# A change to a kernel

A Trainium2 kernel in Tile for eight cores. Each change is traced through the code before it is run; then its result is given, and at the end why.

## The inputs

From the reference program:

~~~python
kernel_name = 'mk_prb_d1_jaxref_r8_e028c8'
~~~

The reference program's inputs, by name, type and shape, before any split over the cores:

~~~text
L0_attn_x: bfloat16 [2, 1024, 128]
L0_attn_W: bfloat16 [128, 256]
L0_attn_b: bfloat16 [256]
L0_attn_gamma: bfloat16 [128]
L0_attn_beta: bfloat16 [128]
L0_ffn_g1: bfloat16 [128]
L0_ffn_g2: bfloat16 [128]
L0_ffn_w_down: bfloat16 [128, 64]
L0_ffn_wq: bfloat16 [64, 64]
L0_ffn_wk: bfloat16 [64, 64]
L0_ffn_wv: bfloat16 [64, 64]
L0_ffn_w_up: bfloat16 [64, 128]
L0_ffn_router_w: bfloat16 [128, 8]
L0_ffn_w1: bfloat16 [8, 128, 256]
L0_ffn_w2: bfloat16 [8, 256, 128]
L0_ffn_w3: bfloat16 [8, 128, 256]
~~~

## The kernel

This version passes the check below.

~~~python
import math
import numpy as np
import ml_dtypes
import concourse.bass as bass
from concourse import mybir
from concourse.replica_groups import get_dma_mask_from_physical
from concourse.libnrt import PhysicalAddress, logical_to_physical_core_id
DT = mybir.dt
ALU = mybir.AluOpType
ACTF = mybir.ActivationFunctionType
AX = mybir.AxisListType
F32, F32R, BF, FH = DT.float32, DT.float32r, DT.bfloat16, DT.float16
S, D, L, H, E, FF = 1024, 128, 64, 16, 8, 256
OFF = 68.0
NS = 32
BIG = 3.0e38
def input_shard_spec():
    return {"L0_attn_x": ("core_a", None, None)}
def _consts():
    bf = ml_dtypes.bfloat16
    p = np.arange(128)
    c0 = (1.0 + 1e-5) ** -0.5
    cen = (np.eye(128) - 1.0 / 128) * c0
    rowmask = (p[:, None] // 16 == np.arange(8)[None, :]).astype(np.float32)
    sel = np.zeros((128, 128), np.float32)
    for h in range(16):
        for e in range(2):
            for d in range(4):
                sel[4 * h + d, 8 * h + 4 * e + d] = 1
    pos = np.arange(S, dtype=np.float32)
    inv = (1.0 / np.float32(10000.0) ** (np.arange(0, 4, 2, dtype=np.float32) / np.float32(4))).astype(np.float32)
    ang = (pos[:, None] * inv[None, :]).astype(np.float32).astype(np.float64)
    co, si = np.cos(ang), np.sin(ang)
    tab = np.stack([co[:, 0], co[:, 0], co[:, 1], co[:, 1], -si[:, 0], si[:, 0], -si[:, 1], si[:, 1]], -1)
    tabk = tab.reshape(8, 128, 8).transpose(1, 0, 2).reshape(128, 64)
    f32c = np.concatenate([cen, rowmask, tabk, np.eye(128)], 1).astype(np.float32)
    hfc = np.eye(128).astype(np.float16).view(bf)
    bfc = np.concatenate([np.eye(128).astype(bf), sel.astype(bf), hfc], 1)
    jf, jb = [], []
    k = np.arange(128)
    i32 = np.arange(32)
    for j in range(4):
        own = tab.reshape(256, 4, 8)[:, j].reshape(2, 128, 8).transpose(1, 0, 2).reshape(128, 16) * 0.5
        m01 = np.where(k[:, None] <= 4 * i32[None, :] + j, BIG, 0.0)
        jf.append(np.concatenate([own, m01], 1))
        smask = np.where(np.arange(512)[None, :] <= 4 * p[:, None] + j, 0.0, -1e30)
        jb.append(smask)
    return f32c, bfc, np.stack(jf).astype(np.float32), np.stack(jb).astype(bf)
def kernel(tc, ins, outs):
    nc = tc.nc
    Pool, PE, DVE, ACT = mybir.EngineType.Pool, mybir.EngineType.PE, mybir.EngineType.DVE, mybir.EngineType.Activation
    V, A, G, T, Y = nc.vector, nc.scalar, nc.gpsimd, nc.tensor, nc.sync
    f32c_n, bfc_n, jf_n, jb_n = _consts()
    f32c_d = nc.inline_tensor(f32c_n, name="c_f32")
    bfc_d = nc.inline_tensor(bfc_n, name="c_bf")
    jf_d = nc.inline_tensor(jf_n, name="c_jf")
    jb_d = nc.inline_tensor(jb_n, name="c_jb")
    x = ins["L0_attn_x"]
    out = outs[0]
    g = lambda n: ins["L0_ffn_" + n]
    a_ = lambda n: ins["L0_attn_" + n]
    with tc.sbuf_pool(name="sb", bufs=1) as sb, tc.sbuf_pool(name="pp", bufs=5) as pp, \
            tc.psum_pool(name="ps", bufs=2) as ps:
        def st(shape, dt=F32, name=None):
            return sb.tile(shape, dt, name=name)
        def psS(dt=F32):
            return ps.tile([128, 1024 if dt == F32 else 2048], dt, name="psS" + str(dt), tag="S")
        def psM(dt=F32):
            return ps.tile([128, 512 if dt == F32 else 1024], dt, name="psM" + str(dt), tag="M")
        every = st([128, 2, 2, 4, 128], BF, "every")
        mine = [st([128, 128], BF, "mine%d" % u) for u in range(2)]
        xt = st([128, 8, 128], BF, "xt")
        xo = st([128, 2, 128], BF, "xo")
        fc = st([128, 328], F32, "fc")
        bc = st([128, 384], BF, "bc")
        jf = st([128, 48], F32, "jf")
        jb = st([128, 512], BF, "jb")
        wd = st([128, 64], BF, "wd")
        g1 = st([128, 1], BF, "g1")
        g2 = st([128, 1], BF, "g2")
        wraw = st([64, 3, 64], BF, "wraw")
        gw = st([128, 256], BF, "gw")
        bcol = st([128, 2], BF, "bcol")
        gam = st([128, 128], BF, "gam")
        bet = st([128, 128], BF, "bet")
        wup = st([64, 128], BF, "wup")
        rw = st([128, 8], BF, "rw")
        w1 = st([128, E, FF], BF, "w1")
        w3 = st([128, E, FF], BF, "w3")
        w2 = st([128, E, 2, 128], BF, "w2")
        xv = x[0].rearrange("(c p) d -> p c d", p=128)
        pid_g = G.partition_id()
        j_g = pid_g % 4
        G.dma_start(out=xo[:], in_=x[0].rearrange("(c p j) d -> p c j d", p=128, j=4)[:, :, bass.ds(j_g, 1), :].rearrange("p c o d -> p c (o d)"))
        G.dma_start(out=jf[:], in_=jf_d[bass.ds(j_g, 1)].rearrange("o p f -> p (o f)"))
        G.dma_start(out=jb[:], in_=jb_d[bass.ds(j_g, 1)].rearrange("o p f -> p (o f)"))
        warm = st([128, 512], BF, "warm")
        onesf = st([128, 1], F32, "onesf")
        dmy = st([128, 1], F32, "dmy")
        V.memset(onesf[:], 1.0)
        A.activation(dmy[:], onesf[:], ACTF.Exp)
        Y.dma_start(out=wd[:], in_=g("w_down")[:, :])
        Y.dma_start(out=g1[:], in_=g("g1").rearrange("(p o) -> p o", o=1))
        Y.dma_start(out=xt[:, 0:4, :], in_=xv[:, 0:4, :])
        Y.dma_start(out=fc[:], in_=f32c_d[:, :])
        for n, w in ((0, "wk"), (1, "wq")):
            Y.dma_start(out=wraw[:, n, :], in_=g(w)[:, :])
        A.dma_start(out=bc[:], in_=bfc_d[:, :])
        A.dma_start(out=wraw[:, 2, :], in_=g("wv")[:, :])
        A.dma_start(out=xt[:, 4:8, :], in_=xv[:, 4:8, :])
        j_v = V.partition_id() % 4
        cen = fc[:, 0:128]
        rmask = fc[:, 128:136]
        tabk = fc[:, 136:200].rearrange("p (c f) -> p c f", c=8)
        idf = fc[:, 200:328]
        hc = bc[:, 256:384].bitcast(FH)
        idb = bc[:, 0:128]
        sel = bc[0:64, 128:256]
        tabq = jf[:, 0:16].rearrange("p (c f) -> p c f", c=2)
        m01 = jf[:, 16:48]
        vaug = st([128, 8, 16, 36], F32R, "vaug")
        kslot = st([128, 8, 16, 16], FH, "kslot")
        qslot = st([128, 2, 16, 16], FH, "qslot")
        mhalf = st([128, 10, 1], F32, "mhalf")
        def rsq(o_, i_, eps):
            n = i_.free_size()
            V.tensor_scalar(out=o_, in0=i_, scalar1=eps, scalar2=None, op0=ALU.add)
            G.tensor_tensor(out=o_, in0=o_, in1=mhalf[:, 0:n, :] if len(o_.shape) == 3 else mhalf[:, 0:n, 0], op=ALU.pow)
        st6 = st([128, 10, 6], F32, "st6")
        mv = st([128, 10, 2], F32, "mv")
        r2 = st([128, 10, 1], F32, "r2")
        rr = st([128, 10, 1], F32, "rr")
        xT = st([128, 10, 128], BF, "xT")
        src = lambda c: xo[:, c, :] if c < 2 else xt[:, c - 2, :]
        def stats(c0, c1):
            for c in range(c0, c1):
                V.bn_stats(out=st6[:, c, :], in_=src(c))
                V.bn_aggr(out=mv[:, c, :], in_=st6[:, c, :])
        def x_transpose(c0, c1, eng):
            pt = psM(BF)
            for c in range(c0, c1):
                T.transpose(pt[:, (c - c0) * 128:(c - c0 + 1) * 128], src(c), idb)
            o_, i_ = xT[:, c0:c1, :], pt[:, 0:128 * (c1 - c0)].rearrange("p (c t) -> p c t", t=128)
            (A.copy(o_, i_) if eng is A else V.tensor_copy(o_, i_))
        wdf = st([128, 64], F32, "wdf")
        wcat = st([64, 5, 64], BF, "wcat")
        g1f = st([128, 1], F32, "g1f")
        wdh = st([64, 128], FH, "wdh")
        wdl = st([64, 128], FH, "wdl")
        whi = st([128, 5, 64], FH, "whi")
        wlo = st([128, 5, 64], FH, "wlo")
        def rope_mul(psk, pss, tb, n, nm):
            kA = st([128, n, 16, 4], F32, nm + "A")
            kB = st([128, n, 16, 4], F32, nm + "B")
            bcst = lambda ap: ap.unsqueeze(2).to_broadcast([128, n, 16, 4])
            V.tensor_tensor(out=kA[:], in0=psk, in1=bcst(tb[:, :, 0:4]), op=ALU.mult)
            V.tensor_tensor(out=kB[:], in0=pss, in1=bcst(tb[:, :, 4:8]), op=ALU.mult)
            return kA, kB
        def rope_add(ab):
            V.tensor_tensor(out=ab[0][:], in0=ab[0][:], in1=ab[1][:], op=ALU.add)
            return ab[0]
        tk = st([128, 8, 8], F32, "tk")
        tq = st([128, 2, 8], F32, "tq")
        KT = st([128, 2, 1024], FH, "KT")
        def kv_mm(c0, c1, alloc):
            pk = alloc()
            n = c1 - c0
            pkv = pk[:, 0:256 * n].rearrange("p (c f) -> p c f", c=n)
            for c in range(c0, c1):
                o_ = pkv[:, c - c0, 0:192].rearrange("p (s f) -> p s f", s=3)
                T.matmul(o_, lhsT=xT[:, 2 + c, :], rhs=whi[:, 0::2, :], start=True, stop=False)
                T.matmul(o_, lhsT=xT[:, 2 + c, :], rhs=wlo[:, 0::2, :], start=False, stop=True)
            return pkv[:, :, 0:192].rearrange("p c (s h d) -> p c s h d", s=3, h=16)
        def k_mul(pkv, c0, c1):
            n = c1 - c0
            V.tensor_tensor(out=tk[:, c0:c1], in0=tabk[:, c0:c1], in1=r2[:, 2 + c0:2 + c1].to_broadcast([128, n, 8]), op=ALU.mult)
            return rope_mul(pkv[:, :, 0], pkv[:, :, 1], tk[:, c0:c1, :], n, "k%d" % c0), c0, c1
        def k_hi(kk):
            ab, c0, c1 = kk
            n = c1 - c0
            rk = rope_add(ab)
            ks_ = kslot[:, c0:c1].rearrange("p c h s -> p (c h) s")
            rk_ = rk[:].rearrange("p c h d -> p (c h) d")
            A.copy(ks_[:, :, 0:8].rearrange("p x (t d) -> p x t d", t=2), rk_.unsqueeze(2).to_broadcast([128, n * 16, 2, 4]))
            return ks_, rk_
        def k_lo(kk):
            ks_, rk_ = kk
            V.tensor_tensor(out=ks_[:, :, 8:12], in0=rk_, in1=ks_[:, :, 0:4], op=ALU.subtract)
        def k_trans(c0, c1):
            n = c1 - c0
            pt = psM(FH)
            for gg in range(2):
                for u in range(n):
                    T.transpose(pt[:, (gg * n + u) * 128:(gg * n + u + 1) * 128],
                                kslot[:, c0 + u, 8 * gg:8 * gg + 8, :].rearrange("p h s -> p (h s)"), hc)
            A.copy(KT[:, :, c0 * 128:c1 * 128], pt[:, 0:256 * n].rearrange("p (a t) -> p a t", a=2))
        def v_part(pkv, c0, c1):
            n = c1 - c0
            rv = st([128, n, 16, 4], F32, "rv%d" % c0)
            V.tensor_tensor(out=rv[:], in0=pkv[:, :, 2], in1=r2[:, 2 + c0:2 + c1, :].unsqueeze(3).to_broadcast([128, n, 16, 4]), op=ALU.mult)
            va = vaug[:, c0:c1].rearrange("p c h e -> p (c h) e")
            rv_ = rv[:].rearrange("p c h d -> p (c h) d")
            G.tensor_copy(va[:, :, 0:4], rv_)
            G.tensor_tensor(out=va[:, :, 4:8], in0=rv_, in1=va[:, :, 0:4].bitcast(F32), op=ALU.subtract)
        def q_mm(u):
            pq = psM()
            o_ = pq[:, 0:128].rearrange("p (s f) -> p s f", s=2)
            T.matmul(o_, lhsT=xT[:, u, :], rhs=whi[:, 1:4:2, :], start=True, stop=False)
            T.matmul(o_, lhsT=xT[:, u, :], rhs=wlo[:, 1:4:2, :], start=False, stop=True)
            return pq[:, 0:128].rearrange("p (c s h d) -> p c s h d", c=1, s=2, h=16)
        def q_hi(pqv, u):
            V.tensor_tensor(out=tq[:, u:u + 1], in0=tabq[:, u:u + 1], in1=r2[:, u:u + 1].to_broadcast([128, 1, 8]), op=ALU.mult)
            rq = rope_add(rope_mul(pqv[:, :, 0], pqv[:, :, 1], tq[:, u:u + 1], 1, "q%d" % u))
            qs_ = qslot[:, u]
            rq_ = rq[:, 0]
            A.copy(qs_.rearrange("p x (t d) -> p x t d", d=4)[:, :, 0:3:2, :], rq_.unsqueeze(2).to_broadcast([128, 16, 2, 4]))
            return qs_, rq_
        def q_lo(qq):
            qs_, rq_ = qq
            V.tensor_tensor(out=qs_[:, :, 4:8], in0=rq_, in1=qs_[:, :, 0:4], op=ALU.subtract)
        qT = st([128, 2, 2, 128], FH, "qT")
        def q_trans(u, evac=True):
            pts = []
            for gg in range(2):
                if gg == 0 or not evac:
                    pt = psM(FH)
                o_ = pt[:, gg * 128:(gg + 1) * 128]
                T.transpose(o_, qslot[:, u, 8 * gg:8 * gg + 8, :].rearrange("p h s -> p (h s)"), hc)
                pts.append(o_)
            if evac:
                A.copy(qT[:, u].rearrange("p a b -> p (a b)"), pt[:, 0:256])
            return pts
        qx = st([128, 2, 16, 128], FH, "qx")
        def q_expand(u, src_, heads, eng):
            for h in heads:
                if eng is V:
                    V.tensor_scalar(out=qx[:, u, h, :], in0=src_(h // 8), scalar1=rmask[:, h % 8:h % 8 + 1], scalar2=None, op0=ALU.mult)
                else:
                    A.activation(qx[:, u, h, :], src_(h // 8), ACTF.Copy, scale=rmask[:, h % 8:h % 8 + 1])
        ksd = st([128, 2, 8, NS], FH, "ksd")
        mxs = st([128, 2, 16], F32, "mxs")
        def sample_mm(u):
            p1 = psM()
            for gg in range(2):
                o_ = p1[:, gg * 8 * NS:(gg + 1) * 8 * NS]
                T.matmul(o_, lhsT=qT[:, u, gg, :], rhs=ksd[:, gg].rearrange("p h k -> p (h k)"), start=True, stop=(u == 1))
                if u == 0:
                    T.matmul(o_.rearrange("p (h k) -> p h k", h=8), lhsT=idb,
                             rhs=jb[:, 0:NS].unsqueeze(1).to_broadcast([128, 8, NS]), start=False, stop=True)
            return p1
        def sample_max(u, p1):
            V.tensor_reduce(out=mxs[:, u, :], in_=p1[:, 0:16 * NS].rearrange("p (h k) -> p h k", h=16), axis=AX.X, op=ALU.max)
            V.tensor_scalar(out=qslot[:, u, :, 12:13], in0=mxs[:, u, :].unsqueeze(2), scalar1=-1.0, scalar2=-OFF, op0=ALU.mult, op1=ALU.add)
        xn = st([128, 8, 128], BF, "xn")
        xnT = st([128, 1024], BF, "xnT")
        xno = st([128, 2, 128], F32, "xno")
        bh = st([128, 3], F32, "bh")
        th = st([128, 1024], F32, "th")
        gv = st([128, 1024], F32, "gv")
        tkk = st([128, 1024], F32, "tkk")
        ga = st([128, 1024], F32, "ga")
        gb = st([128, 1024], F32, "gb")
        hs = st([128, 1024], F32, "hs")
        ho = st([128, 256], F32, "ho")
        base = st([128, 2, 128], F32, "base")
        yy = st([128, 2, 128], F32, "yy")
        mvy = st([128, 2, 2], F32, "mvy")
        sty = st([128, 2, 6], F32, "sty")
        ry = st([128, 2, 1], F32, "ry")
        wup8 = st([128, 128], F32, "wup8")
        g2s = st([128, 1], F32, "g2s")
        wr = st([128, 8], F32, "wr")
        def fill():
            qe = lambda gg: qT[:, 0, gg, :]
            pk4 = kv_mm(4, 6, psM)
            k4 = k_hi(k_mul(pk4, 4, 6))
            yield
            v_part(pk4, 4, 6)
            k_lo(k4)
            k_trans(4, 6)
            pk6 = kv_mm(6, 8, psM)
            k6 = k_hi(k_mul(pk6, 6, 8))
            yield
            v_part(pk6, 6, 8)
            k_lo(k6)
            k_trans(6, 8)
            pq0 = q_mm(0)
            q0 = q_hi(pq0, 0)
            yield
            q_lo(q0)
            q_trans(0)
            xn_(0, 8)
            yield
            p1 = sample_mm(0)
            pt0 = psM(BF)
            for c in range(4):
                T.transpose(pt0[:, c * 128:(c + 1) * 128], xn[:, c, :], idb)
            yield
            sample_max(0, p1)
            V.tensor_copy(xnT[:, 0:512], pt0[:, 0:512])
            pt1 = psM(BF)
            for c in range(4):
                T.transpose(pt1[:, c * 128:(c + 1) * 128], xn[:, 4 + c, :], idb)
            yield
            V.tensor_copy(xnT[:, 512:1024], pt1[:, 0:512])
            q_trans(0)
            yield
            for k in range(2):
                sl_ = slice(k * 512, (k + 1) * 512)
                ph = psM()
                T.matmul(ph[:], lhsT=gw[:, 0:128], rhs=xnT[:, sl_], start=True, stop=True)
                A.activation(th[:, sl_], ph[:], ACTF.Tanh, scale=0.5, bias=bh[:, 0:1])
                G.tensor_scalar(out=th[:, sl_], in0=th[:, sl_], scalar1=0.5, scalar2=0.5, op0=ALU.mult, op1=ALU.add)
                q_expand(0, qe, range(8 * k, 8 * k + 4), V)
                yield
                pk_ = psM()
                T.matmul(pk_[:], lhsT=gw[:, 128:256], rhs=xnT[:, sl_], start=True, stop=True)
                A.activation(tkk[:, sl_], pk_[:], ACTF.Tanh, scale=0.5, bias=bh[:, 1:2])
                G.tensor_scalar(out=ga[:, sl_], in0=tkk[:, sl_], scalar1=-0.5, scalar2=0.5, op0=ALU.mult, op1=ALU.add)
                q_expand(0, qe, range(8 * k + 4, 8 * k + 8), V)
                yield
                V.scalar_tensor_tensor(out=gv[:, sl_], in0=ph[:], scalar=bh[:, 2:3], in1=th[:, sl_], op0=ALU.add, op1=ALU.max)
                yield
                for q in range(2):
                    sq = slice(k * 512 + q * 256, k * 512 + q * 256 + 256)
                    V.scalar_tensor_tensor(out=gb[:, sq], in0=ga[:, sq], scalar=-1.0, in1=gv[:, sq], op0=ALU.add, op1=ALU.mult)
                    V.tensor_tensor_scan(out=hs[:, sq], data0=ga[:, sq], data1=gb[:, sq],
                                         initial=0.0 if k + q == 0 else hs[:, sq.start - 1:sq.start], op0=ALU.mult, op1=ALU.add)
                    yield
            pt = psM()
            T.matmul(pt[:, 0:128], lhsT=sel, rhs=wup[:], start=True, stop=True)
            V.tensor_copy(wup8[:], pt[:, 0:128])
            V.tensor_copy(ho[:].unsqueeze(2), hs[:].rearrange("p (i j) -> p i j", j=4)[:, :, bass.ds(j_v, 1)])
            for c in range(2):
                V.tensor_scalar(out=xno[:, c, :], in0=xo[:, c, :], scalar1=mv[:, c, 0:1], scalar2=rr[:, c, :], op0=ALU.subtract, op1=ALU.mult)
            pt = psM()
            for u in range(2):
                T.transpose(pt[:, u * 128:(u + 1) * 128], ho[:, u * 128:(u + 1) * 128], idf)
            yield
            V.tensor_tensor(out=yy[:], in0=xno[:], in1=pt[:, 0:256].rearrange("p (u d) -> p u d", u=2), op=ALU.subtract)
            for u in range(2):
                V.bn_stats(out=sty[:, u, :], in_=yy[:, u, :])
            for u in range(2):
                V.bn_aggr(out=mvy[:, u, :], in_=sty[:, u, :])
            rsq(ry[:], mvy[:, :, 1:2], 1e-6)
            yield
            for u in range(2):
                V.tensor_scalar(out=base[:, u, :], in0=yy[:, u, :], scalar1=mvy[:, u, 0:1], scalar2=ry[:, u, :], op0=ALU.subtract, op1=ALU.mult)
            G.tensor_tensor(out=base[:], in0=base[:], in1=gam[:].unsqueeze(1).to_broadcast([128, 2, 128]), op=ALU.mult)
            G.tensor_tensor(out=base[:], in0=base[:], in1=bet[:].unsqueeze(1).to_broadcast([128, 2, 128]), op=ALU.add)
            G.tensor_tensor(out=base[:], in0=base[:], in1=xo[:], op=ALU.add)
            yield
        def xn_(c0, c1):
            for c in range(c0, c1):
                V.tensor_scalar(out=xn[:, c, :], in0=xt[:, c, :], scalar1=mv[:, 2 + c, 0:1], scalar2=rr[:, 2 + c, :], op0=ALU.subtract, op1=ALU.mult)
        HPM = {128: 4, 96: 4, 64: 8, 32: 8}
        def attention(u, fillers):
            i0 = 128 * u
            po = ps.tile([36, 4, 128], F32, name="po%d" % u, tag="O")
            todo = []
            nb = 4 * (u + 1)
            for b in range(nb):
                lo = max(0, 32 * b - i0)
                n = 128 - lo
                hp = HPM[n]
                for h0 in range(0, 8, hp):
                    todo.append((b, lo, n, hp, h0))
            N = len(todo)
            spt, Pt = {}, {}
            def S_(t):
                b, lo, n, hp, h0 = todo[t]
                spt[t] = s_ps = psS()
                for k in range(2):
                    ha = h0 + 8 * k
                    T.matmul(s_ps[:, k * 512:k * 512 + hp * n].rearrange("p (h i) -> p h i", h=hp),
                             lhsT=KT[:, ha // 8, b * 128:(b + 1) * 128],
                             rhs=qx[:, u, ha:ha + hp, lo:128], start=True, stop=True)
            def E_(t):
                b, lo, n, hp, h0 = todo[t]
                Pt[t] = P = pp.tile([128, 2, hp, n], F32R, name="P", tag="P")
                A.activation(P[:].rearrange("p a h i -> p a (h i)"),
                             spt[t][:].rearrange("p (a c) -> p a c", a=2)[:, :, 0:hp * n], ACTF.Exp)
                if 32 * b >= i0:
                    v = P[:, :, :, 0:32].rearrange("p a h i -> p (a h) i")
                    V.tensor_tensor(out=v, in0=v.bitcast(F32), in1=m01.unsqueeze(1).to_broadcast([128, 2 * hp, 32]), op=ALU.min)
            def PV_(t):
                b, lo, n, hp, h0 = todo[t]
                for k in range(2):
                    for hh in range(hp):
                        h = h0 + 8 * k + hh
                        gq, p_ = divmod(h, 4)
                        w0 = 36 * h - 9 * p_
                        T.matmul(po[:, gq, lo:128], lhsT=vaug[:, b].rearrange("p h e -> p (h e)")[:, w0:w0 + 36],
                                 rhs=Pt[t][:, k, hh, :], start=(b == 0 and h == 0), stop=(b == nb - 1 and h == 15), skip_group_check=True)
            for t in range(N + 2):
                if t < N:
                    S_(t)
                    E_(t)
                if t >= 2:
                    PV_(t - 2)
                if t >= 1:
                    for f in fillers:
                        next(f, None)
            return po
        xa = st([128, 2, 128], F32, "xa")
        xaT = st([128, 2, 128], F32, "xaT")
        ts = st([128, 2, 128], BF, "ts")
        tT = st([128, 2, 128], BF, "tT")
        ss = st([128, 2, 1], F32, "ss")
        r3 = st([128, 2, 1], F32, "r3")
        jnk = st([128, 2, 128], F32, "jnk")
        gate = st([128, 2, 8], F32, "gate")
        acc = st([128, 2, 128], F32, "acc")
        lg = st([128, 2, 8], F32, "lg")
        m8 = st([128, 2, 8], F32, "m8")
        nb_ = st([128, 2, 1], F32, "nb")
        gs = st([128, 2, 2], F32, "gs")
        oT = st([36, 2, 4, 128], F32, "oT")
        rl = st([128, 2, 16, 1], F32, "rl")
        on = st([128, 2, 16, 8], F32, "on")
        onT = st([128, 2, 128], F32, "onT")
        def chain(u, po):
            A.copy(oT[:, u], po[:])
            pt = psM()
            for gq in range(4):
                T.transpose(pt[:, gq * 36:(gq + 1) * 36], oT[:, u, gq, :], idf[0:36, 0:36])
            yield
            ptv = pt[:, 0:144].rearrange("p (h e) -> p h e", h=16)
            V.reciprocal(rl[:, u], ptv[:, :, 8:9])
            V.tensor_tensor(out=on[:, u], in0=ptv[:, :, 0:8], in1=rl[:, u].to_broadcast([128, 16, 8]), op=ALU.mult)
            pt2 = psM()
            T.transpose(pt2[:, 0:128], on[:, u].rearrange("p h e -> p (h e)"), idf)
            yield
            V.tensor_copy(onT[:, u], pt2[:, 0:128])
            pu = psM()
            T.matmul(pu[:, 0:128], lhsT=onT[:, u], rhs=wup8[:], start=True, stop=True)
            yield
            V.tensor_tensor(out=xa[:, u, :], in0=xno[:, u, :], in1=pu[:, 0:128], op=ALU.add)
            V.scalar_tensor_tensor(out=jnk[:, u, :], in0=xa[:, u, :], scalar=1.0, in1=xa[:, u, :], op0=ALU.mult, op1=ALU.mult, accum_out=ss[:, u, :])
            rsq(r3[:, u, :], ss[:, u, :], 128e-5)
            pt = psM()
            T.transpose(pt[:, 0:128], xa[:, u, :], idf)
            A.copy(xaT[:, u, :], pt[:, 0:128])
            yield
            V.tensor_scalar(out=ts[:, u, :], in0=xa[:, u, :], scalar1=r3[:, u, :], scalar2=None, op0=ALU.mult)
            ptt = psM(BF)
            T.transpose(ptt[:, 0:128], ts[:, u, :], idb)
            pl = psM()
            T.matmul(pl[:, 0:8], lhsT=xaT[:, u, :], rhs=wr[:], start=True, stop=True)
            V.tensor_scalar(out=tT[:, u, :], in0=ptt[:, 0:128], scalar1=g2s[:], scalar2=None, op0=ALU.mult)
            G.tensor_tensor(out=acc[:, u, :], in0=xa[:, u, :], in1=base[:, u, :], op=ALU.add)
            yield
            V.tensor_copy(lg[:, u, :], pl[:, 0:8])
            V.max(out=m8[:, u, :], in_=lg[:, u, :])
            V.tensor_scalar(out=nb_[:, u, :], in0=m8[:, u, 0:1], scalar1=m8[:, u, 1:2], scalar2=r3[:, u, :], op0=ALU.subtract, op1=ALU.mult)
            A.activation(nb_[:, u, :], nb_[:, u, :], ACTF.Tanh, scale=0.5)
            yield
            V.tensor_scalar(out=gs[:, u, 0:1], in0=nb_[:, u, :], scalar1=0.5, scalar2=0.5, op0=ALU.mult, op1=ALU.add)
            V.tensor_scalar(out=gs[:, u, 1:2], in0=nb_[:, u, :], scalar1=-0.5, scalar2=0.5, op0=ALU.mult, op1=ALU.add)
            V.tensor_scalar(out=gate[:, u, :], in0=lg[:, u, :], scalar1=m8[:, u, 0:1], scalar2=gs[:, u, 0:1], op0=ALU.is_equal, op1=ALU.mult)
            V.tensor_scalar(out=lg[:, u, :], in0=lg[:, u, :], scalar1=m8[:, u, 1:2], scalar2=gs[:, u, 1:2], op0=ALU.is_equal, op1=ALU.mult)
            V.tensor_tensor(out=gate[:, u, :], in0=gate[:, u, :], in1=lg[:, u, :], op=ALU.max)
            yield
        def moe(u, fillers):
            hid = {}
            def H_(i):
                ph2 = psS()
                phv = ph2[:].rearrange("p (e w f t) -> p e w f t", e=2, w=2, f=2)
                for q in range(2):
                    for wi, w in enumerate((w1, w3)):
                        for f in range(2):
                            T.matmul(phv[:, q, wi, f], lhsT=w[:, 2 * i + q, f * 128:(f + 1) * 128], rhs=tT[:, u, :], start=True, stop=True)
                pv = ph2[:].rearrange("p (e w c) -> p e w c", e=2, w=2)
                sl = pp.tile([128, 2, 256], BF, name="sl", tag="sl")
                A.activation(sl[:], pv[:, :, 0], ACTF.Silu)
                hid[i] = hd = pp.tile([128, 2, 2, 128], BF, name="hid", tag="hid")
                V.tensor_tensor(out=hd[:].rearrange("p e f t -> p e (f t)"), in0=sl[:], in1=pv[:, :, 1], op=ALU.mult)
            def Y_(i):
                py = ps.tile([128, 512], F32, name="py", tag="O")
                for q in range(2):
                    for f in range(2):
                        T.matmul(py[:, q * 128:(q + 1) * 128], lhsT=hid[i][:, q, f], rhs=w2[:, 2 * i + q, f, :], start=(f == 0), stop=(f == 1))
                for q in range(2):
                    e = 2 * i + q
                    V.scalar_tensor_tensor(out=mine[u][:] if e == E - 1 else acc[:, u, :], in0=py[:, q * 128:(q + 1) * 128],
                                           scalar=gate[:, u, e:e + 1], in1=acc[:, u, :], op0=ALU.mult, op1=ALU.add)
            for i in range(6):
                if i < 4:
                    H_(i)
                for f in fillers:
                    next(f, None)
                if i >= 2:
                    Y_(i - 2)
        with tc.manual_schedule(engines={PE, DVE, ACT, Pool}):
            V.memset(warm[:], 0.0)
            V.memset(vaug[:, 0:4, :, 9:36].bitcast(F32), 0.0)
            G.memset(mhalf[:], -0.5)
            G.memset(kslot[:, :, :, 12:16], 1.0)
            G.memset(qslot[:, :, :, 12:16], 0.0)
            pwm = ps.tile([128, 512], F32, name="pwm", tag="O")
            def heat(n):
                for k in range(n):
                    T.matmul(pwm[:], lhsT=warm[:, 0:128], rhs=warm[:], start=True, stop=True)
            def pw2(c0, c1):
                rsq(r2[:, c0:c1], mv[:, c0:c1, 1:2], 1e-10 / (1 + 1e-5))
            heat(7)
            V.tensor_copy(g1f[:], g1[:])
            V.tensor_scalar(out=wdf[:], in0=wd[:], scalar1=g1f[:], scalar2=None, op0=ALU.mult)
            pw = psM()
            T.matmul(pw[0:64, 0:128], lhsT=wdf[:], rhs=cen, start=True, stop=True)
            A.copy(wdh[:], pw[0:64, 0:128])
            stats(2, 3)
            pw2(2, 3)
            x_transpose(2, 6, A)
            V.tensor_tensor(out=wdl[:], in0=pw[0:64, 0:128], in1=wdh[:], op=ALU.subtract)
            V.tensor_copy(wcat[:, 0:2, :], wraw[:, 0:2, :])
            wsv = wcat[:, 2:4, :].rearrange("p m (a two) -> p (m a) two", two=2)
            wrv = wraw[:, 0:2, :].rearrange("p m (a two) -> p (m a) two", two=2)
            V.tensor_copy(wsv[:, :, 0:1], wrv[:, :, 1:2])
            V.tensor_copy(wsv[:, :, 1:2], wrv[:, :, 0:1])
            V.tensor_copy(wcat[:, 4, :], wraw[:, 2, :])
            heat(1)
            pw = psM()
            T.matmul(pw[:, 0:320], lhsT=wdh[:], rhs=wcat[:].rearrange("p a f -> p (a f)"), start=True, stop=False)
            T.matmul(pw[:, 0:320], lhsT=wdl[:], rhs=wcat[:].rearrange("p a f -> p (a f)"), start=False, stop=True)
            pwv = pw[:, 0:320].rearrange("p (a f) -> p a f", a=5)
            stats(0, 2)
            pw2(0, 2)
            A.copy(whi[:], pwv)
            x_transpose(0, 2, A)
            V.tensor_tensor(out=wlo[:], in0=pwv, in1=whi[:], op=ALU.subtract)
            stats(3, 6)
            pw2(3, 6)
            G.memset(vaug[:, 4:8, :, 9:36].bitcast(F32), 0.0)
            heat(3)
            pk0 = kv_mm(0, 1, psS)
            pq1 = q_mm(1)
            k0 = k_hi(k_mul(pk0, 0, 1))
            q1 = q_hi(pq1, 1)
            pk1 = kv_mm(1, 4, psS)
            k_lo(k0)
            k1 = k_mul(pk1, 1, 4)
            q_lo(q1)
            heat(3)
            k_trans(0, 1)
            q_trans(1)
            x_transpose(6, 10, A)
            k1 = k_hi(k1)
            V.tensor_copy(vaug[:, :, :, 8:9].rearrange("p c h o -> p (c h) o"), onesf[:].unsqueeze(2).to_broadcast([128, 128, 1]))
            heat(3)
            for gg in range(2):
                V.tensor_tensor(out=ksd[:, gg], in0=KT[:, gg, 0:NS].unsqueeze(1).to_broadcast([128, 8, NS]),
                                in1=rmask.unsqueeze(2).to_broadcast([128, 8, NS]), op=ALU.mult)
            p1 = sample_mm(1)
            k_lo(k1)
            k_trans(1, 4)
            heat(5)
            sample_max(1, p1)
            q1p = q_trans(1, False)
            heat(4)
            q_expand(1, lambda gg: q1p[gg], range(0, 4), V)
            q_expand(1, lambda gg: q1p[gg], range(8, 12), A)
            q_expand(1, lambda gg: q1p[gg], range(4, 8), V)
            q_expand(1, lambda gg: q1p[gg], range(12, 16), A)
            v_part(pk0, 0, 1)
            v_part(pk1, 1, 4)
            stats(6, 10)
            pw2(6, 10)
            rsq(rr[:], mv[:, :, 1:2], 1e-5)
            Y.dma_start(out=gw[:], in_=a_("W")[:, :])
            Y.dma_start(out=bcol[:], in_=a_("b").rearrange("(a p) -> p a", a=2))
            Y.dma_start(out=wup[:], in_=g("w_up")[:, :])
            Y.dma_start(out=rw[:], in_=g("router_w")[:, :])
            Y.dma_start(out=g2[:], in_=g("g2").rearrange("(p o) -> p o", o=1))
            Y.dma_start(out=gam[:], in_=a_("gamma")[:].partition_broadcast(128))
            Y.dma_start(out=bet[:], in_=a_("beta")[:].partition_broadcast(128))
            Y.dma_start(out=w1[:], in_=g("w1").rearrange("e d f -> d e f"))
            Y.dma_start(out=w3[:], in_=g("w3").rearrange("e d f -> d e f"))
            Y.dma_start(out=w2[:], in_=g("w2").rearrange("e (a p) d -> p e a d", p=128))
            G.memset(every[:].rearrange("p a b c d -> p (a b c d)").bitcast(F32), 0.0)
            V.tensor_scalar(out=bh[:, 0:2], in0=bcol[:], scalar1=0.5, scalar2=None, op0=ALU.mult)
            V.tensor_scalar(out=bh[:, 2:3], in0=bcol[:, 0:1], scalar1=0.5, scalar2=None, op0=ALU.add)
            V.tensor_scalar(out=g2s[:], in0=g2[:], scalar1=math.sqrt(128.0), scalar2=None, op0=ALU.mult)
            V.tensor_scalar(out=wr[:], in0=rw[:], scalar1=g2s[:], scalar2=None, op0=ALU.mult)
            fl = fill()
            po1 = attention(1, [fl])
            ch1 = chain(1, po1)
            po0 = attention(0, [fl, ch1])
            for _ in fl:
                pass
            for _ in ch1:
                pass
            A.activation(dmy[:], onesf[:], ACTF.Silu)
            ch0 = chain(0, po0)
            with tc.collective(replica_groups=[list(range(8))], shared_outs=[every[:]], sems=2) as cc:
                def gather(u):
                    recv = cc.sems[1 - u]
                    for arm in tc.SwitchCoreId([Pool], n=128):
                        r = arm.logical % 8
                        base_l = arm.logical - r
                        pa = lambda l: logical_to_physical_core_id(l, 0)
                        if r == 0:
                            rinc = sum(bin(get_dma_mask_from_physical(pa(base_l + q), pa(base_l))).count("1") for q in range(1, 8))
                            if u == 1:
                                cc.wait_entry_barrier(synchronizes=[])
                            cc.wait_inc(recv, rinc, acquire=[every[:, u]])
                        else:
                            tgt = pa(base_l)
                            mask = get_dma_mask_from_physical(arm.pa.phys, tgt)
                            ta = PhysicalAddress.from_phys(tgt)
                            cc.remote_dma(every[:, u, r // 4, r % 4, :], mine[u][:], remote_sem=recv, pid=ta.pnc, routing_id=ta.rid, dma_engine_mask=mask)
                def store(u):
                    ov = out.rearrange("b (c p j) d -> c p b j d", c=2, j=4)
                    Y.dma_start(out=ov[u, :, 1], in_=every[:, u, 1])
                    A.dma_start(out=ov[u, :, 0, 1:4], in_=every[:, u, 0, 1:4])
                    Y.dma_start(out=ov[u, :, 0, 0], in_=mine[u][:])
                moe(1, [ch0])
                for _ in ch0:
                    pass
                gather(1)
                moe(0, [])
                gather(0)
            store(1)
            store(0)
~~~

## The check

Each version is built for the chip and then run in the instruction-level simulator with its race detector on. The run must end, and the outputs must be finite and agree with the reference within bounds. A version can fail by a data race, a semaphore race, a deadlock, NaN or inf, wrong values, a read of memory that it has not written, or a refusal by the build. The simulator fills memory that was never written with NaN and refuses most reads of bytes that still belong to an earlier tile. Tile gives a tile its slot at its first write; tiles of one tag take their slots in the order in which the code first writes them, while other ready work may be reordered; a deadlock over slots is found when the kernel is built.

## Change 1, to the kernel above

~~~diff
--- before.py
+++ after.py
@@ -71,7 +71,8 @@
         mine = [st([128, 128], BF, "mine%d" % u) for u in range(2)]
         xt = st([128, 8, 128], BF, "xt")
         xo = st([128, 2, 128], BF, "xo")
-        fc = st([128, 328], F32, "fc")
+        cen = st([128, 128], F32, "cen")
+        fc = st([128, 200], F32, "fc")
         bc = st([128, 384], BF, "bc")
         jf = st([128, 48], F32, "jf")
         jb = st([128, 512], BF, "jb")
@@ -100,19 +101,19 @@
         V.memset(onesf[:], 1.0)
         A.activation(dmy[:], onesf[:], ACTF.Exp)
         Y.dma_start(out=wd[:], in_=g("w_down")[:, :])
-        Y.dma_start(out=g1[:], in_=g("g1").rearrange("(p o) -> p o", o=1))
+        Y.dma_start(out=cen[:], in_=f32c_d[:, 0:128])
         Y.dma_start(out=xt[:, 0:4, :], in_=xv[:, 0:4, :])
-        Y.dma_start(out=fc[:], in_=f32c_d[:, :])
-        for n, w in ((0, "wk"), (1, "wq")):
-            Y.dma_start(out=wraw[:, n, :], in_=g(w)[:, :])
+        Y.dma_start(out=wraw[:, 0, :], in_=g("wk")[:, :])
+        Y.dma_start(out=wraw[:, 1, :], in_=g("wq")[:, :])
+        Y.dma_start(out=fc[:], in_=f32c_d[:, 128:328])
+        A.dma_start(out=g1[:], in_=g("g1").rearrange("(p o) -> p o", o=1))
         A.dma_start(out=bc[:], in_=bfc_d[:, :])
         A.dma_start(out=wraw[:, 2, :], in_=g("wv")[:, :])
         A.dma_start(out=xt[:, 4:8, :], in_=xv[:, 4:8, :])
         j_v = V.partition_id() % 4
-        cen = fc[:, 0:128]
-        rmask = fc[:, 128:136]
-        tabk = fc[:, 136:200].rearrange("p (c f) -> p c f", c=8)
-        idf = fc[:, 200:328]
+        rmask = fc[:, 0:8]
+        tabk = fc[:, 8:72].rearrange("p (c f) -> p c f", c=8)
+        idf = fc[:, 72:200]
         hc = bc[:, 256:384].bitcast(FH)
         idb = bc[:, 0:128]
         sel = bc[0:64, 128:256]
@@ -142,6 +143,8 @@
                 T.transpose(pt[:, (c - c0) * 128:(c - c0 + 1) * 128], src(c), idb)
             o_, i_ = xT[:, c0:c1, :], pt[:, 0:128 * (c1 - c0)].rearrange("p (c t) -> p c t", t=128)
             (A.copy(o_, i_) if eng is A else V.tensor_copy(o_, i_))
+        def pw2(c0, c1):
+            rsq(r2[:, c0:c1], mv[:, c0:c1, 1:2], 1e-10 / (1 + 1e-5))
         wdf = st([128, 64], F32, "wdf")
         wcat = st([64, 5, 64], BF, "wcat")
         g1f = st([128, 1], F32, "g1f")
@@ -230,13 +233,13 @@
             if evac:
                 A.copy(qT[:, u].rearrange("p a b -> p (a b)"), pt[:, 0:256])
             return pts
-        qx = st([128, 2, 16, 128], FH, "qx")
+        qx = [[st([128, 4, 128], FH, "qx%d%d" % (u, i)) for i in range(4)] for u in range(2)]
         def q_expand(u, src_, heads, eng):
             for h in heads:
                 if eng is V:
-                    V.tensor_scalar(out=qx[:, u, h, :], in0=src_(h // 8), scalar1=rmask[:, h % 8:h % 8 + 1], scalar2=None, op0=ALU.mult)
+                    V.tensor_scalar(out=qx[u][h // 4][:, h % 4, :], in0=src_(h // 8), scalar1=rmask[:, h % 8:h % 8 + 1], scalar2=None, op0=ALU.mult)
                 else:
-                    A.activation(qx[:, u, h, :], src_(h // 8), ACTF.Copy, scale=rmask[:, h % 8:h % 8 + 1])
+                    A.activation(qx[u][h // 4][:, h % 4, :], src_(h // 8), ACTF.Copy, scale=rmask[:, h % 8:h % 8 + 1])
         ksd = st([128, 2, 8, NS], FH, "ksd")
         mxs = st([128, 2, 16], F32, "mxs")
         def sample_mm(u):
@@ -272,6 +275,12 @@
         wr = st([128, 8], F32, "wr")
         def fill():
             qe = lambda gg: qT[:, 0, gg, :]
+            k_trans(1, 4)
+            x_transpose(6, 10, A)
+            stats(6, 10)
+            pw2(6, 10)
+            rsq(rr[:], mv[:, :, 1:2], 1e-5)
+            yield
             pk4 = kv_mm(4, 6, psM)
             k4 = k_hi(k_mul(pk4, 4, 6))
             yield
@@ -290,7 +299,12 @@
             q_lo(q0)
             q_trans(0)
             xn_(0, 8)
-            yield
+            for c in range(2):
+                V.tensor_scalar(out=xno[:, c, :], in0=xo[:, c, :], scalar1=mv[:, c, 0:1], scalar2=rr[:, c, :], op0=ALU.subtract, op1=ALU.mult)
+            yield
+            pt = psM()
+            T.matmul(pt[:, 0:128], lhsT=sel, rhs=wup[:], start=True, stop=True)
+            V.tensor_copy(wup8[:], pt[:, 0:128])
             p1 = sample_mm(0)
             pt0 = psM(BF)
             for c in range(4):
@@ -327,12 +341,7 @@
                     V.tensor_tensor_scan(out=hs[:, sq], data0=ga[:, sq], data1=gb[:, sq],
                                          initial=0.0 if k + q == 0 else hs[:, sq.start - 1:sq.start], op0=ALU.mult, op1=ALU.add)
                     yield
-            pt = psM()
-            T.matmul(pt[:, 0:128], lhsT=sel, rhs=wup[:], start=True, stop=True)
-            V.tensor_copy(wup8[:], pt[:, 0:128])
             V.tensor_copy(ho[:].unsqueeze(2), hs[:].rearrange("p (i j) -> p i j", j=4)[:, :, bass.ds(j_v, 1)])
-            for c in range(2):
-                V.tensor_scalar(out=xno[:, c, :], in0=xo[:, c, :], scalar1=mv[:, c, 0:1], scalar2=rr[:, c, :], op0=ALU.subtract, op1=ALU.mult)
             pt = psM()
             for u in range(2):
                 T.transpose(pt[:, u * 128:(u + 1) * 128], ho[:, u * 128:(u + 1) * 128], idf)
@@ -371,10 +380,11 @@
                 b, lo, n, hp, h0 = todo[t]
                 spt[t] = s_ps = psS()
                 for k in range(2):
-                    ha = h0 + 8 * k
-                    T.matmul(s_ps[:, k * 512:k * 512 + hp * n].rearrange("p (h i) -> p h i", h=hp),
-                             lhsT=KT[:, ha // 8, b * 128:(b + 1) * 128],
-                             rhs=qx[:, u, ha:ha + hp, lo:128], start=True, stop=True)
+                    for q in range(0, hp, 4):
+                        ha = h0 + 8 * k + q
+                        T.matmul(s_ps[:, k * 512 + q * n:k * 512 + (q + 4) * n].rearrange("p (h i) -> p h i", h=4),
+                                 lhsT=KT[:, ha // 8, b * 128:(b + 1) * 128],
+                                 rhs=qx[u][ha // 4][:, :, lo:128], start=True, stop=True)
             def E_(t):
                 b, lo, n, hp, h0 = todo[t]
                 Pt[t] = P = pp.tile([128, 2, hp, n], F32R, name="P", tag="P")
@@ -448,7 +458,6 @@
             pl = psM()
             T.matmul(pl[:, 0:8], lhsT=xaT[:, u, :], rhs=wr[:], start=True, stop=True)
             V.tensor_scalar(out=tT[:, u, :], in0=ptt[:, 0:128], scalar1=g2s[:], scalar2=None, op0=ALU.mult)
-            G.tensor_tensor(out=acc[:, u, :], in0=xa[:, u, :], in1=base[:, u, :], op=ALU.add)
             yield
             V.tensor_copy(lg[:, u, :], pl[:, 0:8])
             V.max(out=m8[:, u, :], in_=lg[:, u, :])
@@ -463,6 +472,7 @@
             yield
         def moe(u, fillers):
             hid = {}
+            G.tensor_tensor(out=acc[:, u, :], in0=xa[:, u, :], in1=base[:, u, :], op=ALU.add)
             def H_(i):
                 ph2 = psS()
                 phv = ph2[:].rearrange("p (e w f t) -> p e w f t", e=2, w=2, f=2)
@@ -501,13 +511,11 @@
             def heat(n):
                 for k in range(n):
                     T.matmul(pwm[:], lhsT=warm[:, 0:128], rhs=warm[:], start=True, stop=True)
-            def pw2(c0, c1):
-                rsq(r2[:, c0:c1], mv[:, c0:c1, 1:2], 1e-10 / (1 + 1e-5))
             heat(7)
             V.tensor_copy(g1f[:], g1[:])
             V.tensor_scalar(out=wdf[:], in0=wd[:], scalar1=g1f[:], scalar2=None, op0=ALU.mult)
             pw = psM()
-            T.matmul(pw[0:64, 0:128], lhsT=wdf[:], rhs=cen, start=True, stop=True)
+            T.matmul(pw[0:64, 0:128], lhsT=wdf[:], rhs=cen[:], start=True, stop=True)
             A.copy(wdh[:], pw[0:64, 0:128])
             stats(2, 3)
             pw2(2, 3)
@@ -539,34 +547,29 @@
             q1 = q_hi(pq1, 1)
             pk1 = kv_mm(1, 4, psS)
             k_lo(k0)
-            k1 = k_mul(pk1, 1, 4)
             q_lo(q1)
-            heat(3)
+            heat(2)
             k_trans(0, 1)
             q_trans(1)
-            x_transpose(6, 10, A)
-            k1 = k_hi(k1)
-            V.tensor_copy(vaug[:, :, :, 8:9].rearrange("p c h o -> p (c h) o"), onesf[:].unsqueeze(2).to_broadcast([128, 128, 1]))
+            k1 = k_mul(pk1, 1, 4)
             heat(3)
             for gg in range(2):
                 V.tensor_tensor(out=ksd[:, gg], in0=KT[:, gg, 0:NS].unsqueeze(1).to_broadcast([128, 8, NS]),
                                 in1=rmask.unsqueeze(2).to_broadcast([128, 8, NS]), op=ALU.mult)
             p1 = sample_mm(1)
-            k_lo(k1)
-            k_trans(1, 4)
-            heat(5)
+            k1 = k_hi(k1)
+            heat(3)
             sample_max(1, p1)
             q1p = q_trans(1, False)
-            heat(4)
+            heat(3)
             q_expand(1, lambda gg: q1p[gg], range(0, 4), V)
             q_expand(1, lambda gg: q1p[gg], range(8, 12), A)
             q_expand(1, lambda gg: q1p[gg], range(4, 8), V)
             q_expand(1, lambda gg: q1p[gg], range(12, 16), A)
+            k_lo(k1)
+            V.tensor_copy(vaug[:, :, :, 8:9].rearrange("p c h o -> p (c h) o"), onesf[:].unsqueeze(2).to_broadcast([128, 128, 1]))
             v_part(pk0, 0, 1)
             v_part(pk1, 1, 4)
-            stats(6, 10)
-            pw2(6, 10)
-            rsq(rr[:], mv[:, :, 1:2], 1e-5)
             Y.dma_start(out=gw[:], in_=a_("W")[:, :])
             Y.dma_start(out=bcol[:], in_=a_("b").rearrange("(a p) -> p a", a=2))
             Y.dma_start(out=wup[:], in_=g("w_up")[:, :])
~~~

### Trace

1. Hunks in order.
- `cen` becomes its own `[128,128]` F32 tile and `fc` shrinks to 200 columns.
- DMA queue order: `cen` on sync, `g1` moved to the scalar queue, `fc` loaded from columns 128:328; `rmask`, `tabk`, `idf` re-indexed.
- `pw2` is defined earlier.
- `qx` becomes eight `[128,4,128]` FH tiles, with `q_expand` indexing `qx[u][h // 4][:, h % 4, :]`.
- `fill` gains a first stage (`k_trans(1,4)`, `x_transpose(6,10)`, stats, `rr`) and a yield; `xno` and `wup8` move earlier in it (tag M).
- `S_` splits into 4-head matmuls (tag S).
- The `acc` seed moves from `chain` to `moe` (Pool).
- The prologue reorders `k_mul`, `k_hi`, `k_lo`, `vaug` ones and heat counts.

2. Constants. `f32c` is cen 128, rowmask 8, tabk 64, eye 128, total 328. Columns 128:328 give 200, so rmask 0:8, tabk 8:72, idf 72:200 are exact. The only kernel read of `cen` is `rhs=cen[:]`, written by its DMA. Bytes per partition: 512 + 800 = 1312 = 328·4, so no growth. `g1` still loads before `V.tensor_copy(g1f[:], g1[:])` in code order.

3. `pw2` uses `rsq`, `r2`, `mv`. `r2` and `mv` are made above it, and both `fill` and the schedule block see the name. Closed.

4. `qx` indices. Heads 0-15 map to tiles 0-3, slot h%4. For u=1, V writes 0-3 and 4-7 and A writes 8-11 and 12-15, so every slot is written before `attention(1)`. V reads `q1p[0]` and A reads `q1p[1]`; these are separate psM tiles, each one full bank (2 KiB), so no bank is shared.

5. `S_` by hand. hp=4, n=128: only q=0, columns k*512 to k*512+512, tile `ha//4`. hp=4, n=96: 384 columns. hp=8, n=64: q=0 gives 0:256 with ha=0, q=4 gives 256:512 with ha=4; for k=1, ha=8 and 12, `KT` index 1. n=32: 128+128. E_ reads `0:hp*n`, all written.
Does the second `start=True` in one bank hurt the first half? The Trainium skill's PSUM page says `first_mm` clears bits, not data; each matmul is complete in itself (`stop=True`) and nothing accumulates later. Closed.

6. Prologue on the in-order engines. `k_mul(pk1,1,4)` needs r2[3:6] from `pw2(3, 6)`: earlier. `ksd` reads KT 0:32, from `k_trans(0, 1)`: earlier. `k_hi(k1)` follows its `k_mul`; `k_lo(k1)` precedes `attention(1)`. The first `q_trans(1)` needs `q_lo(q1)`, which is above it.
Tag M order: pq1, k_trans, q_trans, p1, then two q1p tiles. The second q1p tile needs p1 freed, which `sample_max(1, p1)` above does. Tag S: pk0 and pk1 hold both slots until `v_part(pk1, 1, 4)`, which is above `S_(0)`. `v_part` writes vaug 0:8, ones go to 8:9, memsets to 9:36: disjoint. No cycle.

7. Does anything need KT chunks 1-7 or xT chunks 6-9 before `fill` makes them? `attention(1)`: todo 0-1 are b=0, 2-3 b=1, up to 8-9 b=4, 10-11 b=5, 12 b=6, 13 b=7; N=14. Fillers run at t=1..15, after S_(t).
- t=0 and t=1 use KT 0:128 only.
- t=1 runs the new stage: KT 128:512, xT 6:10, r2, rr.
- t=2 uses b=1, written. Stage 2 there runs `kv_mm(4, 6)`, which reads xT[6:8]: written at stage 1.
- Stage 3 (t=3) writes KT 512:768; its first user is t=8. Stage 4 (t=4) writes KT 768:1024; first user t=12.
- `PV_` of b=4 runs at t=10, after v_part at stage 3.
- `rr` reads mv for all ten chunks: stats 0:2, 2:3, 3:6 in the prologue and 6:10 just above.
Closed.

8. Is qx for u=0 complete before `attention(0)`? With the added yield the stages are: 9 heads 0-3, 10 heads 4-7, 11-13 scan of k=0, 14 heads 8-11, 15 heads 12-15. Fifteen filler calls reach stage 15 exactly. All four tiles are written before `S_(0)` of u=0. Closed with no slack.

9. `attention(0)`: todo has 2+2+1+1=6, so t=0..7, seven filler calls. fl runs stages 16-21 at t=1..6; base is written in 21, at t=6. ch1 reaches its fifth stage at t=5, where `acc` used to read base; there it would have been early. The line now sits at the head of `moe`, after `for _ in fl`. `xno` (stage 5) and `wup8` (stage 6) both precede ch1 stages 3 and 4. Closed.

10. Tag M with two slots. Stage 1: k_trans then x_transpose; both q1p tiles have their readers above, and 768 FH columns fit 1024. Stage 3: v_part releases pk4 before `k_trans` and pk6 need slots. Stage 6: pt, p1, pt0 is three tiles, but `V.tensor_copy(wup8[:], pt[:, 0:128])` releases pt before pt0's transposes. Stage 7: `sample_max` releases p1 before pt1.
`ph` lives 9 to 11 and 14 to 16, beside one pk_. At t=1 of `attention(0)` stage 16 reads ph before ch1 takes a slot. t=4: the ho transpose tile beside pu; `xa` reads pu before ch1's third tile is written. t=5: yy reads the ho tile, then ptt and pl. Every waited release is emitted earlier, so no slot cycle.

11. The moved Pool instruction. For `moe(0)`, `G.tensor_tensor(out=acc[:, u, :]` now follows `gather(1)` on Pool. On core 0, Pool first sits in `cc.wait_inc(recv, rinc, ...)`. Can that wait depend on the later `acc`? The increments come from the other cores' `cc.remote_dma(... mine[u][:] ...)` with u=1; `mine[1]` comes from `moe(1)`, whose `acc` seed is issued before `gather(1)`. ch0 is also drained before it. So the wait can be met, then the u=0 seed runs, then Y_(0) on DVE reads it. Operands are SBUF only, legal for Pool. Semaphore use `cc.sems[1 - u]` is unchanged.

12. `acc[:,1]` in `moe(1)` reads xa[:,1] and base, both complete, and ch0 touches u=0 slices only. `xno` and `wup8` reads are typed as before; `wup` has its DMA issued before `fill` starts.

13. Weighing. No step leaves a fault. The riskiest new access is stage 1's late fill of KT, xT and r2, closed by `k_trans(1, 4)` running at t=1 ahead of b=1 at t=2; next is the Pool seed behind `gather(1)`, closed by the dependence of that wait on `mine[1]` alone. The forecast is that the version passes.

Verdict before the run: it passes the check (chance of passing: 88 in 100).

### Result

The version passed the check.

## Why change 1 passed

A near version read memory that it had not written, or went out of bounds:

~~~text
concourse.bass_interp.WorkerFailure: Worker process crashed during simulation: 1 (exit code 1), 2 (exit code 1), 3 (exit code 1), 4 (exit code 1), 5 (exit code 1), 6 (exit code 1), 7 (exit code 1), 8 (exit code 1)
Worker 1 raised RuntimeError: Attempt to read data for sbuf tensor wup8_194 (id: 78) accessed memory that's uninitialized
(The other workers' errors are in this exception's `raised`, and on stderr.)
~~~

From that version to this one:

~~~diff
--- before.py
+++ after.py
@@ -300,5 +300,10 @@
             q_trans(0)
             xn_(0, 8)
-            yield
+            for c in range(2):
+                V.tensor_scalar(out=xno[:, c, :], in0=xo[:, c, :], scalar1=mv[:, c, 0:1], scalar2=rr[:, c, :], op0=ALU.subtract, op1=ALU.mult)
+            yield
+            pt = psM()
+            T.matmul(pt[:, 0:128], lhsT=sel, rhs=wup[:], start=True, stop=True)
+            V.tensor_copy(wup8[:], pt[:, 0:128])
             p1 = sample_mm(0)
             pt0 = psM(BF)
@@ -337,10 +342,5 @@
                                          initial=0.0 if k + q == 0 else hs[:, sq.start - 1:sq.start], op0=ALU.mult, op1=ALU.add)
                     yield
-            pt = psM()
-            T.matmul(pt[:, 0:128], lhsT=sel, rhs=wup[:], start=True, stop=True)
-            V.tensor_copy(wup8[:], pt[:, 0:128])
             V.tensor_copy(ho[:].unsqueeze(2), hs[:].rearrange("p (i j) -> p i j", j=4)[:, :, bass.ds(j_v, 1)])
-            for c in range(2):
-                V.tensor_scalar(out=xno[:, c, :], in0=xo[:, c, :], scalar1=mv[:, c, 0:1], scalar2=rr[:, c, :], op0=ALU.subtract, op1=ALU.mult)
             pt = psM()
             for u in range(2):
@@ -459,5 +459,4 @@
             T.matmul(pl[:, 0:8], lhsT=xaT[:, u, :], rhs=wr[:], start=True, stop=True)
             V.tensor_scalar(out=tT[:, u, :], in0=ptt[:, 0:128], scalar1=g2s[:], scalar2=None, op0=ALU.mult)
-            G.tensor_tensor(out=acc[:, u, :], in0=xa[:, u, :], in1=base[:, u, :], op=ALU.add)
             yield
             V.tensor_copy(lg[:, u, :], pl[:, 0:8])
@@ -474,4 +473,5 @@
         def moe(u, fillers):
             hid = {}
+            G.tensor_tensor(out=acc[:, u, :], in0=xa[:, u, :], in1=base[:, u, :], op=ALU.add)
             def H_(i):
                 ph2 = psS()
~~~

The riskiest point is the stage count. `fill` gains a leading stage, so it now has 21. `attention(1)` has 14 items and calls the filler at t=1 to 15, so `attention(0)` starts `fl` at stage 16. With `[fl, ch1]`, `ch1` stage 3 runs at t=3 beside `fl` stage 18, and `T.matmul(pu[:, 0:128], lhsT=onT[:, u], rhs=wup8[:]` reads `wup8` there.

In the near version `V.tensor_copy(wup8[:], pt[:, 0:128])` still stood in stage 19, at t=4, after that read. The message names it: `wup8_194 ... accessed memory that's uninitialized`. Before the change `fill` had 20 stages, the copy was stage 18, and `fl` precedes `ch1` in the list, so it came just in time.

This version writes `wup8` in stage 6, inside `attention(1)`. The old `acc` seed in `ch1` stage 5 (t=5) would likewise have read `base` before stage 21 (t=6). Not run, since `wup8` stopped the near version first. Moving the seed to `moe`, after `for _ in fl:`, closes it.

The rule comes from the code and the message: a read waits only for writes that stand before it in code order, so a first write placed after the read comes too late.

On a chip. No chip run of this version is shown, and a pass in the simulator leaves that open.

The trace in hindsight. The forecast was right. Step 9 decided it, naming both the `wup8` order and the `base` order; neither fault is in the passing version.

Step 11 is false in "Pool first sits in `cc.wait_inc(recv, rinc, ...)`": by default `wait_inc` only declares a count and holds no engine; later accesses to the acquired `every[:, u]` wait. Its conclusion stands, because the `acc` seed does not touch `every`. Step 13 repeats the error in "closed by the dependence of that wait on `mine[1]` alone": the seed is not held by `wait_inc` there.

Step 8 is loose in "11-13 scan of k=0": stage 11 only forms `gv`, and the scan runs in stages 12 and 13. Its count of stages stands.

Step 10 is false in "before ch1's third tile is written": the chain's psM tiles run `pt`, `pt2`, `pu`, `pt`, so `pu` is the third and the tile written next is the fourth.

The pass settles the slot doubts of steps 6 and 10 for the build, and the order doubts of steps 7 and 8 in the simulator.

To carry over. When a stage is added at the front of a generator that is interleaved with another, recount at which trip each of its late writes falls against the other generator's reads, and include the order of the generators within one trip.
